# A change to a kernel

A Trainium2 kernel in raw Bass. Each change is traced through the code before it is run; then its result is given, and at the end why.

## The inputs

From the reference program:

~~~python
kernel_name = 'mk_adj_seq_d1_adj_r2_a7f8b7'
~~~

The reference program's inputs, by name, type and shape:

~~~text
x: float32 [8, 1024, 256]
adj: float32 [8, 1024, 1024]
L0_gnn_Wq: float32 [256, 256]
L0_gnn_bq: float32 [256]
L0_gnn_Wk: float32 [256, 256]
L0_gnn_bk: float32 [256]
L0_gnn_Wv: float32 [256, 256]
L0_gnn_bv: float32 [256]
L0_gnn_Wo: float32 [256, 256]
L0_gnn_bo: float32 [256]
L0_gnn_gamma: float32 [256]
L0_gnn_beta: float32 [256]
~~~

## The kernel

This version passes the check below.

~~~python
from contextlib import ExitStack
import concourse.bass as bass
from concourse import mybir
F32 = mybir.dt.float32
F32R = mybir.dt.float32r
ALU = mybir.AluOpType
ACT = mybir.ActivationFunctionType
P = 128
B, N, D, H = 8, 1024, 256, 8
DK = D // H
DC = D // P
SCALE = float(DK) ** -0.5
LN_EPS = 1e-05
ADJ_MIN = 1e-08
NEVER = 3.0e38
HALVES = 2
TOK = N // HALVES
TT = TOK // P
OUTS = 6
QT = 2
PAIR = QT * P
PAIRS = B * N // PAIR
PPB = N // PAIR
UNITS = H * QT
QUADS = 2
QH = H // QUADS
KT = N // P
HK = KT // 2
AHEAD = 2
LSLOTS = 4
GROUPS = P // DK
K_PART = [0, 1, 0, 1]
Q_PART = [0, 0, 1, 1]
PV_STEPS = {2: (0,), 3: (1,), 4: (2,), 5: (3,), 6: (4,), 7: (5,), 8: (6, 7)}
INV_STEP = 1
OUT_STEP = 10
RING = 3
USES = []
for _j in range(UNITS):
    USES.append(("a", _j))
    if _j % 8 == INV_STEP:
        USES.append(("inv", 1 - _j // 8))
    if _j - OUT_STEP in range(QT):
        USES.append(("out", _j - OUT_STEP))
    USES.append(("b", _j))
assert len(USES) % RING == 0 and (USES.index(("out", 1)) - USES.index(("out", 0))) == RING
SCALAR_TAKES_A = (6, 14)
def unit(j):
    return 2 * (j // 4) + j % 2, (j % 4) // 2
def evacuator(use):
    return "vector" if use[0] == "a" and use[1] not in SCALAR_TAKES_A else "scalar"
def evacuated(use, engine):
    return sum(x[0] in "ab" and evacuator(x) == engine for x in USES[:USES.index(use) + 1])
VECTOR_EVACS = evacuated(USES[-1], "vector")
SCALAR_EVACS = evacuated(USES[-1], "scalar")
def bank_of(use):
    return USES.index(use) % RING
def graph_attention(nc, x, xT, adj, wqT, wkT, wvT, woT, bq, bk, bv, bo, gamma, beta, out):
    x_rows = x.rearrange("b t d -> (b t) d")
    adj_rows = adj.rearrange("b q k -> (b q) k")
    out_rows = out.rearrange("b t d -> (b t) d")
    q_dram = nc.dram_tensor("q_parts", (2 * D, B * N), F32, kind="Internal").ap()
    k_dram = nc.dram_tensor("k_parts", (2 * D, B * N), F32, kind="Internal").ap()
    v_dram = nc.dram_tensor("v_scratch", (B * N, D), F32, kind="Internal").ap()
    q_store = q_dram.rearrange("(l m p) t -> p m l t", l=2, m=DC)
    k_store = k_dram.rearrange("(l m p) t -> p m l t", l=2, m=DC)
    with ExitStack() as ctx:
        def sb(name, shape, dt=F32, scope=ctx):
            return scope.enter_context(nc.sbuf_tensor(name, shape, dt))
        def sem(name):
            return ctx.enter_context(nc.semaphore(name))
        ident = sb("ident", [P, P])
        bq_col = sb("bq_col", [P, DC])
        bqs_col = sb("bqs_col", [P, DC])
        bk_col = sb("bk_col", [P, DC])
        bv_row = sb("bv_row", [P, D])
        bo_row = sb("bo_row", [P, D])
        gamma_row = sb("gamma_row", [P, D])
        beta_row = sb("beta_row", [P, D])
        wo = sb("wo", [P, DC, D])
        minus_half = sb("minus_half", [P, QT])
        k_stack = sb("k_stack", [P, H, N], F32R)
        q_stack = [sb(f"q_stack{q}", [P, QH, PAIR], F32R) for q in range(QUADS)]
        v_sb = sb("v_sb", [P, KT, D])
        adj_in = [sb(f"adj_in{t}", [P, N]) for t in range(QT)]
        log_adj = [sb(f"log_adj{t}", [P, N]) for t in range(QT)]
        neg_logits = [sb(f"neg_logits{s}", [P, N]) for s in range(LSLOTS)]
        neg_max = [sb(f"neg_max{s}", [P, 1]) for s in range(LSLOTS)]
        probs = [sb(f"probs{s}", [P, N]) for s in range(2)]
        row_sum = [sb(f"row_sum{q}", [P, QT, QH]) for q in range(QUADS)]
        inv_sum = [sb(f"inv_sum{q}", [P, QT, QH]) for q in range(QUADS)]
        inv_wide = [sb(f"inv_wide{q}", [P, QT, QH, DK]) for q in range(QUADS)]
        inv_bcast = [sb(f"inv_bcast{q}", [P, PAIR]) for q in range(QUADS)]
        attn_T = [sb(f"attn_T{q}", [P, PAIR]) for q in range(QUADS)]
        x_bo = sb("x_bo", [P, QT, D])
        resid = sb("resid", [P, QT, D])
        stats = sb("stats", [P, QT, 6])
        mean_var = sb("mean_var", [P, QT, 2])
        rstd = sb("rstd", [P, 2, QT])
        normed = sb("normed", [P, QT, D])
        with ExitStack() as early:
            w_raw = [sb(f"w_raw{i}", [P, DC, D], F32, early) for i in range(3)]
            w_hi = [sb(f"w_hi{i}", [P, DC, D], F32R, early) for i in range(3)]
            w_lo = [sb(f"w_lo{i}", [P, DC, D], F32R, early) for i in range(3)]
            xT_in = [sb(f"xT_in{h}", [P, DC, TOK], F32, early) for h in range(HALVES)]
            x_hi = [sb(f"x_hi{h}", [P, DC, TOK], F32R, early) for h in range(HALVES)]
            x_lo = [sb(f"x_lo{h}", [P, DC, TOK], F32R, early) for h in range(HALVES)]
            k_out = [sb(f"k_out{h}", [P, DC, 2, TOK], F32R, early) for h in range(HALVES)]
            q_out = [sb(f"q_out{h}", [P, DC, 2, TOK], F32R, early) for h in range(HALVES)]
            v_out = [sb(f"v_out{h}", [P, TT, D], F32, early) for h in range(HALVES)]
        probs_T = [sb(f"probs_T{q}", [P, QH, KT, PAIR]) for q in range(QUADS)]
        with nc.psum_tensor("proj", [P, OUTS, TOK], F32) as proj:
            pass
        score = [ctx.enter_context(nc.psum_tensor(f"score{s}", [P, N], F32)) for s in range(2)]
        ring = [ctx.enter_context(nc.psum_tensor(f"ring{s}", [P, TOK], F32)) for s in range(RING)]
        attn = ctx.enter_context(nc.psum_tensor("attn", [P, TOK], F32))
        weights_in = sem("weights_in")
        consts_in = sem("consts_in")
        ident_ready = sem("ident_ready")
        bias_scaled = sem("bias_scaled")
        w_hi_ready = sem("w_hi_ready")
        w_lo_ready = sem("w_lo_ready")
        xT_loaded = [sem(f"xT_loaded{h}") for h in range(HALVES)]
        x_hi_ready = sem("x_hi_ready")
        x_lo_ready = sem("x_lo_ready")
        proj_ready = sem("proj_ready")
        proj_hi_done = sem("proj_hi_done")
        proj_done = sem("proj_done")
        stored = [sem(f"stored{h}") for h in range(HALVES)]
        k_loaded = [sem(f"k_loaded{i}") for i in range(H // 2)]
        q_loaded = [sem(f"q_loaded{q}") for q in range(QUADS)]
        v_loaded = sem("v_loaded")
        adj_loaded = [sem(f"adj_loaded{t}") for t in range(QT)]
        x_loaded = sem("x_loaded")
        adj_clipped = sem("adj_clipped")
        log_adj_ready = sem("log_adj_ready")
        scores_ready = sem("scores_ready")
        logits_ready = sem("logits_ready")
        probs_ready = sem("probs_ready")
        half_a_ready = sem("half_a_ready")
        half_b_ready = sem("half_b_ready")
        vector_evac = sem("vector_evac")
        scalar_evac = sem("scalar_evac")
        inv_ready = sem("inv_ready")
        inv_widened = sem("inv_widened")
        pv_done = sem("pv_done")
        inv_broadcast = sem("inv_broadcast")
        inv_copied = sem("inv_copied")
        attn_ready = sem("attn_ready")
        out_proj_ready = sem("out_proj_ready")
        x_bo_ready = sem("x_bo_ready")
        resid_ready = sem("resid_ready")
        bn_step = sem("bn_step")
        stats_ready = sem("stats_ready")
        ln_step = sem("ln_step")
        normed_ready = sem("normed_ready")
        out_stored = sem("out_stored")
        def over_steps(eng, body):
            body(0, True, False)
            with eng.Fori(1, B - 1) as b:
                body(b, False, False)
            body(B - 1, False, True)
        def over_pairs(eng, body):
            body(0, False, True, True)
            with eng.Fori(1, PAIRS - 1) as g:
                body(g, True, True, True)
            body(PAIRS - 1, True, True, False)
            body(PAIRS, True, False, False)
        def at(eng, value):
            return value if isinstance(value, int) else eng.to_reg(value)
        block = ctx.enter_context(nc.Block())
        @block.sync
        def _(sp):
            for i, w in enumerate((wkT, wqT, wvT)):
                sp.dma_start(w_raw[i][:], w.rearrange("(c p) n -> p c n", p=P)).then_inc(weights_in, 16)
            def load_xT(b, h):
                sp.dma_start(xT_in[h][:], xT.rearrange("b (c p) t -> p b c t", p=P)
                             [:, bass.ds(b, 1), :, h * TOK:(h + 1) * TOK].rearrange("p o c t -> p (o c) t")).then_inc(xT_loaded[h], 16)
            for h in range(HALVES):
                load_xT(0, h)
            sp.dma_start(bq_col[:], bq).then_inc(consts_in, 16)
            sp.dma_start(bk_col[:], bk).then_inc(consts_in, 16)
            for row, vec in ((bv_row, bv), (bo_row, bo), (gamma_row, gamma), (beta_row, beta)):
                sp.dma_start(row[:], vec.partition_broadcast(P)).then_inc(consts_in, 16)
            sp.dma_start(wo[:], woT.rearrange("(c p) n -> p c n", p=P)).then_inc(consts_in, 16)
            def load_k(i, b):
                for gr in range(GROUPS):
                    row = K_PART[gr] * D + 2 * i * DK
                    sp.dma_start(k_stack[gr * DK:(gr + 1) * DK, 2 * i:2 * i + 2, :].bitcast(F32),
                                 k_dram[row:row + 2 * DK, bass.ds(b * N, N)]
                                 .rearrange("(h d) t -> d h t", h=2)).then_inc(k_loaded[i], 16)
            def load_q(q, g):
                for gr in range(GROUPS):
                    row = Q_PART[gr] * D + q * P
                    sp.dma_start(q_stack[q][gr * DK:(gr + 1) * DK, :, :].bitcast(F32),
                                 q_dram[row:row + P, bass.ds(g * PAIR, PAIR)]
                                 .rearrange("(h d) t -> d h t", h=QH)).then_inc(q_loaded[q], 16)
            def load_v(b):
                sp.dma_start(v_sb[:], v_dram[bass.ds(b * N, N), :]
                             .rearrange("(k p) d -> p k d", p=P)).then_inc(v_loaded, 16)
            def load_adj(t, g):
                sp.dma_start(adj_in[t][:], adj_rows[bass.ds(g * PAIR + t * P, P), :]).then_inc(adj_loaded[t], 16)
            def project(b, first, last):
                for h in range(HALVES):
                    n = HALVES * b + h
                    if not last:
                        sp.wait_ge(weights_in, 16 * 3)
                        sp.wait_ge(x_hi_ready, n + 1)
                        sp.wait_ge(x_lo_ready, n + 1)
                        load_xT(b + 1, h)
                    elif h == 0:
                        for t in range(QT):
                            load_adj(t, 0)
                    else:
                        for half in range(HALVES):
                            sp.wait_ge(stored[half], 16 * 5)
                        load_k(0, 0)
                        load_q(0, 0)
                    for dst, src, done in ((k_store, k_out[h], 2), (q_store, q_out[h], 4)):
                        count = at(sp, OUTS * n + done)
                        sp.wait_ge(weights_in, 16 * 3)
                        sp.wait_ge(proj_done, count)
                        for m in range(DC):
                            sp.dma_start(dst[:, m, :, bass.ds(n * TOK, TOK)],
                                         src[:, m].bitcast(F32)).then_inc(stored[h], 16)
                    count = at(sp, OUTS * n + OUTS)
                    sp.wait_ge(weights_in, 16 * 3)
                    sp.wait_ge(proj_done, count)
                    sp.dma_start(v_dram[bass.ds(n * TOK, TOK), :].rearrange("(k p) d -> p k d", p=P),
                                 v_out[h][:]).then_inc(stored[h], 16)
            over_steps(sp, project)
            for i in range(1, H // 2):
                load_k(i, 0)
            load_q(1, 0)
            load_v(0)
            for h in range(HALVES):
                sp.wait_ge(stored[h], 16 * 5 * B)
            for t in range(QT):
                count = at(sp, t + 1)
                sp.wait_ge(weights_in, 16 * 3)
                sp.wait_ge(log_adj_ready, count)
                load_adj(t, 1)
            def attend(g, batch, new_batch, last_of_batch, more, more_adj):
                if last_of_batch and more:
                    count = at(sp, UNITS * g + 4)
                    sp.wait_ge(weights_in, 16 * 3)
                    sp.wait_ge(scores_ready, count)
                    load_k(0, batch + 1)
                if more:
                    count = at(sp, UNITS * g + 8)
                    sp.wait_ge(weights_in, 16 * 3)
                    sp.wait_ge(scores_ready, count)
                    load_q(0, g + 1)
                    if last_of_batch:
                        load_k(1, batch + 1)
                if new_batch:
                    count = at(sp, QUADS * g)
                    sp.wait_ge(weights_in, 16 * 3)
                    sp.wait_ge(pv_done, count)
                    load_v(batch)
                if last_of_batch and more:
                    count = at(sp, UNITS * g + 12)
                    sp.wait_ge(weights_in, 16 * 3)
                    sp.wait_ge(scores_ready, count)
                    load_k(2, batch + 1)
                if not (isinstance(g, int) and g == 0):
                    count = at(sp, QT * g)
                    sp.wait_ge(weights_in, 16 * 3)
                    sp.wait_ge(resid_ready, count)
                sp.dma_start(x_bo[:], x_rows[bass.ds(g * PAIR, PAIR), :]
                             .rearrange("(s p) d -> p s d", p=P)).then_inc(x_loaded, 16)
                if more:
                    count = at(sp, UNITS * g + 16)
                    sp.wait_ge(weights_in, 16 * 3)
                    sp.wait_ge(scores_ready, count)
                    load_q(1, g + 1)
                    if last_of_batch:
                        load_k(3, batch + 1)
                if more_adj:
                    for t in range(QT):
                        count = at(sp, QT * g + QT + t + 1)
                        sp.wait_ge(weights_in, 16 * 3)
                        sp.wait_ge(log_adj_ready, count)
                        load_adj(t, g + 2)
                if not (isinstance(g, int) and g == 0):
                    store_out(g - 1)
            def store_out(g):
                count = at(sp, g + 1)
                sp.wait_ge(weights_in, 16 * 3)
                sp.wait_ge(normed_ready, count)
                sp.dma_start(out_rows[bass.ds(g * PAIR, PAIR), :].rearrange("(s p) d -> p s d", p=P),
                             normed[:]).then_inc(out_stored, 16)
            def batch_of_pairs(b, first, last):
                g = PPB * b
                attend(g, b, not first, False, True, True)
                attend(g + 1, b, False, False, True, True)
                attend(g + 2, b, False, False, True, not last)
                attend(g + 3, b, False, True, not last, not last)
            over_steps(sp, batch_of_pairs)
            store_out(PAIRS - 1)
            sp.wait_ge(out_stored, 16 * PAIRS)
        @block.tensor
        def _(pe):
            pe.wait_ge(w_hi_ready, 3)
            pe.wait_ge(w_lo_ready, 3)
            def project(b, first, last):
                for h in range(HALVES):
                    n = HALVES * b + h
                    pe.wait_ge(x_hi_ready, n + 1)
                    pe.wait_ge(x_lo_ready, n + 1)
                    for i, w in ((0, 0), (1, 0), (2, 1), (3, 1)):
                        if not (first and h == 0):
                            pe.wait_ge(proj_done, OUTS * (n - 1) + i + 1)
                        m = i % DC
                        terms = [(wp, xp, c) for c in range(DC)
                                 for wp, xp in ((w_hi, x_hi), (w_hi, x_lo), (w_lo, x_hi))]
                        for s, (wp, xp, c) in enumerate(terms):
                            mm = nc.tensor.matmul(proj[:, i, :], wp[w][:, c, m * P:(m + 1) * P], xp[h][:, c, :],
                                                  start=(s == 0), stop=(s == len(terms) - 1))
                        mm.then_inc(proj_ready, 1)
                    for i in (4, 5):
                        if not (first and h == 0):
                            pe.wait_ge(proj_done, OUTS * (n - 1) + i + 1)
                        for half in range(2):
                            t = 2 * (i - 4) + half
                            terms = [(xp, wp, c) for c in range(DC)
                                     for xp, wp in ((x_hi, w_hi), (x_lo, w_hi), (x_hi, w_lo))]
                            for s, (xp, wp, c) in enumerate(terms):
                                mm = nc.tensor.matmul(proj[:, i, half * D:(half + 1) * D],
                                                      xp[h][:, c, t * P:(t + 1) * P], wp[2][:, c, :],
                                                      start=(s == 0), stop=(s == len(terms) - 1))
                        mm.then_inc(proj_ready, 1)
            over_steps(pe, project)
            pe.wait_ge(proj_done, OUTS * HALVES * B)
            pe.wait_ge(ident_ready, 1)
            pe.wait_ge(consts_in, 16 * 7)
            def scores(g, j, first):
                head, t = unit(j)
                quad = j // 8
                if j % 8 == 0:
                    pe.wait_ge(q_loaded[quad], 16 * GROUPS * (g + 1))
                if j % 4 == 0:
                    pe.wait_ge(k_loaded[j // 4], 16 * GROUPS * ((g >> 2) + 1))
                if not (first and j < 2):
                    pe.wait_ge(logits_ready, UNITS * g + j - 1)
                for n in range(2):
                    mm = nc.tensor.matmul(score[j % 2][:, n * TOK:(n + 1) * TOK],
                                          q_stack[quad][:, head % QH, t * P:(t + 1) * P],
                                          k_stack[:, head, n * TOK:(n + 1) * TOK], start=True, stop=True)
                mm.then_inc(scores_ready, 1)
            def ring_free(g, use, first):
                i = USES.index(use)
                before = USES[(i - RING) % len(USES)]
                pairs_back = 1 if i < RING else 0
                if first and (pairs_back or before[0] == "out" or before == ("inv", 1)):
                    return
                if before[0] == "out":
                    pe.wait_ge(resid_ready, QT * (g - 1) + before[1] + 1)
                elif before[0] == "inv":
                    pe.wait_ge(inv_copied, QUADS * g + 1 - before[1])
                elif evacuator(before) == "vector":
                    pe.wait_ge(vector_evac, VECTOR_EVACS * (g - pairs_back) + evacuated(before, "vector"))
                else:
                    pe.wait_ge(scalar_evac, SCALAR_EVACS * (g - pairs_back) + evacuated(before, "scalar"))
            def transposes(g, j, half, first):
                use = ("ab"[half], j)
                ring_free(g, use, first)
                bank = ring[bank_of(use)]
                for k in range(HK):
                    kt = half * HK + k
                    mm = nc.tensor.transpose(bank[:, k * P:(k + 1) * P],
                                             probs[j % 2][:, kt * P:(kt + 1) * P], ident[:])
                mm.then_inc(half_b_ready if half else half_a_ready, 1)
            def values(g, quad, kts, first):
                if kts[0] == 0:
                    last = ("b", 8 * quad + 7)
                    pe.wait_ge(vector_evac, VECTOR_EVACS * g + evacuated(last, "vector"))
                    pe.wait_ge(scalar_evac, SCALAR_EVACS * g + evacuated(last, "scalar"))
                    pe.wait_ge(v_loaded, 16 * ((g >> 2) + 1))
                    if not (first and quad == 0):
                        pe.wait_ge(attn_ready, QUADS * g + quad)
                for kt in kts:
                    for hh in range(QH):
                        head = QH * quad + hh
                        mm = nc.tensor.matmul(attn[hh * DK:(hh + 1) * DK, 0:PAIR],
                                              v_sb[:, kt, head * DK:(head + 1) * DK],
                                              probs_T[quad][:, hh, kt, :], start=(kt == 0), stop=(kt == KT - 1))
                if kts[-1] == KT - 1:
                    mm.then_inc(pv_done, 1)
            def broadcast_inverse(g, quad):
                pe.wait_ge(inv_widened, QUADS * g + quad + 1)
                for t in range(QT):
                    mm = nc.tensor.matmul(ring[bank_of(("inv", quad))][:, t * P:(t + 1) * P],
                                          inv_wide[quad][:, t, :, :].rearrange("p h d -> p (h d)"),
                                          ident[:], start=True, stop=True)
                mm.then_inc(inv_broadcast, 1)
            def output_projection(g, t):
                if t == 0:
                    pe.wait_ge(attn_ready, QUADS * g + QUADS)
                for quad in range(QUADS):
                    mm = nc.tensor.matmul(ring[bank_of(("out", t))][:, 0:D], attn_T[quad][:, t * P:(t + 1) * P],
                                          wo[:, quad, :], start=(quad == 0), stop=(quad == QUADS - 1))
                mm.then_inc(out_proj_ready, 1)
            for j in range(AHEAD):
                scores(0, j, True)
            def attend(g, has_prev, has_cur, has_next):
                first = not has_prev
                if not has_cur:
                    pe.wait_ge(vector_evac, VECTOR_EVACS * g)
                    pe.wait_ge(scalar_evac, SCALAR_EVACS * g)
                for j in range(UNITS):
                    if has_cur:
                        if j + AHEAD < UNITS:
                            scores(g, j + AHEAD, first)
                        elif has_next:
                            scores(g + 1, j + AHEAD - UNITS, False)
                        pe.wait_ge(probs_ready, UNITS * g + j + 1)
                        transposes(g, j, 0, first)
                    if j == 0 and has_prev:
                        values(g - 1, 0, PV_STEPS[8], False)
                    if 2 <= j < 8 and has_prev:
                        values(g - 1, 1, PV_STEPS[j], False)
                    if j == 8 and has_prev:
                        values(g - 1, 1, PV_STEPS[8], False)
                    if j >= 10 and has_cur:
                        values(g, 0, PV_STEPS[j - 8], first)
                    if j == INV_STEP and has_prev:
                        if has_cur:
                            ring_free(g, ("inv", 1), False)
                        broadcast_inverse(g - 1, 1)
                    if j == 8 + INV_STEP and has_cur:
                        ring_free(g, ("inv", 0), first)
                        broadcast_inverse(g, 0)
                    if j - OUT_STEP in range(QT) and has_prev:
                        if has_cur or j > OUT_STEP:
                            ring_free(g, ("out", j - OUT_STEP), first)
                        output_projection(g - 1, j - OUT_STEP)
                    if has_cur:
                        transposes(g, j, 1, first)
            over_pairs(pe, attend)
        @block.scalar
        def _(act):
            nc.scalar.preload_act_table_set("natural_log_exp_and_others")
            for i in range(3):
                if i == 0:
                    act.wait_ge(weights_in, 16 * 3)
                nc.scalar.activation(w_hi[i][:], w_raw[i][:], ACT.Copy,
                                     scale=SCALE if i == 1 else 1.0).then_inc(w_hi_ready, 1)
            def split_x(b, h):
                n = HALVES * b + h
                act.wait_ge(xT_loaded[h], 16 * (b + 1))
                nc.scalar.activation(x_hi[h][:], xT_in[h][:], ACT.Copy).then_inc(x_hi_ready, 1)
            split_x(0, 0)
            act.wait_ge(consts_in, 16 * 7)
            act.wait_ge(bias_scaled, 1)
            def project(b, first, last):
                for h in range(HALVES):
                    n = HALVES * b + h
                    if h == 0 or not last:
                        if not (first and h == 0):
                            act.wait_ge(proj_ready, OUTS * n)
                        split_x(b + h, 1 - h)
                    if not first:
                        act.wait_ge(stored[h], 16 * 5 * b)
                    for i, (dst, bias) in enumerate(((k_out, bk_col), (k_out, bk_col), (q_out, bqs_col), (q_out, bqs_col))):
                        act.wait_ge(proj_ready, OUTS * n + i + 1)
                        m = i % DC
                        nc.scalar.activation(dst[h][:, m, 0, :], proj[:, i, :], ACT.Identity,
                                             bias=bias[:, m:m + 1]).then_inc(proj_hi_done, 1)
            over_steps(act, project)
            def log_adjacency(g, t):
                act.wait_ge(adj_clipped, QT * g + t + 1)
                nc.scalar.activation(log_adj[t][:], adj_in[t][:], ACT.Ln).then_inc(log_adj_ready, 1)
            def exponential(g, j):
                head, t = unit(j)
                act.wait_ge(logits_ready, UNITS * g + j + 1)
                nc.scalar.activation(probs[j % 2][:], neg_logits[j % LSLOTS][:], ACT.Exp,
                                     bias=neg_max[j % LSLOTS][:], scale=-1.0,
                                     accum_out=row_sum[j // 8][:, t, head % QH:head % QH + 1]
                                     ).then_inc(probs_ready, 1)
            for t in range(QT):
                log_adjacency(0, t)
            exponential(0, 0)
            for h in range(HALVES):
                act.wait_ge(stored[h], 16 * 5 * B)
            def copy_inverse(g, quad):
                act.wait_ge(inv_broadcast, QUADS * g + quad + 1)
                nc.scalar.copy(inv_bcast[quad][:], ring[bank_of(("inv", quad))][:, 0:PAIR]).then_inc(inv_copied, 1)
            def attend(g, has_prev, has_cur, has_next):
                for j in range(UNITS):
                    if has_next and j == 12:
                        act.wait_ge(logits_ready, UNITS * g + 14)
                        log_adjacency(g + 1, 0)
                    if has_next and j == 14:
                        act.wait_ge(logits_ready, UNITS * g + 16)
                        log_adjacency(g + 1, 1)
                    if has_cur:
                        if j + 1 < UNITS:
                            exponential(g, j + 1)
                        elif has_next:
                            exponential(g + 1, 0)
                        head, t = unit(j)
                        if j % 8 == 0 and has_prev:
                            act.wait_ge(pv_done, QUADS * g + j // 8 - 1)
                    if j == INV_STEP and has_prev:
                        copy_inverse(g - 1, 1)
                    if j == 8 + INV_STEP and has_cur:
                        copy_inverse(g, 0)
                    if has_cur:
                        for half in range(2):
                            use = ("ab"[half], j)
                            if evacuator(use) == "scalar":
                                act.wait_ge(half_b_ready if half else half_a_ready, UNITS * g + j + 1)
                                nc.scalar.copy(probs_T[j // 8][:, head % QH, half * HK:(half + 1) * HK, t * P:(t + 1) * P],
                                               ring[bank_of(use)][:, :].rearrange("p (k q) -> p k q", k=HK)
                                               ).then_inc(scalar_evac, 1)
            over_pairs(act, attend)
        @block.vector
        def _(dve):
            for i in range(3):
                dve.wait_ge(w_hi_ready, i + 1)
                nc.vector.scalar_tensor_tensor(w_lo[i][:], w_raw[i][:], SCALE if i == 1 else 1.0,
                                               w_hi[i][:].bitcast(F32), ALU.mult, ALU.subtract).then_inc(w_lo_ready, 1)
            def split_x(b, h):
                n = HALVES * b + h
                dve.wait_ge(x_hi_ready, n + 1)
                nc.vector.tensor_tensor(x_lo[h][:], xT_in[h][:], x_hi[h][:].bitcast(F32),
                                        ALU.subtract).then_inc(x_lo_ready, 1)
            split_x(0, 0)
            dve.wait_ge(consts_in, 16 * 7)
            nc.vector.tensor_scalar(bqs_col[:], bq_col[:], SCALE, None, ALU.mult).then_inc(bias_scaled, 1)
            dve.wait_ge(bias_scaled, 1)
            def project(b, first, last):
                for h in range(HALVES):
                    n = HALVES * b + h
                    if h == 0 or not last:
                        if not (first and h == 0):
                            dve.wait_ge(proj_ready, OUTS * n)
                        split_x(b + h, 1 - h)
                    if not first:
                        dve.wait_ge(stored[h], 16 * 5 * b)
                    for i, (dst, bias) in enumerate(((k_out, bk_col), (k_out, bk_col), (q_out, bqs_col), (q_out, bqs_col))):
                        dve.wait_ge(proj_hi_done, 4 * n + i + 1)
                        m = i % DC
                        nc.vector.scalar_tensor_tensor(dst[h][:, m, 1, :], proj[:, i, :], bias[:, m:m + 1],
                                                       dst[h][:, m, 0, :].bitcast(F32), ALU.add,
                                                       ALU.subtract).then_inc(proj_done, 1)
                    for i in (4, 5):
                        dve.wait_ge(proj_ready, OUTS * n + i + 1)
                        t = 2 * (i - 4)
                        nc.vector.tensor_tensor(v_out[h][:, t:t + 2, :],
                                                proj[:, i, :].rearrange("p (s d) -> p s d", s=2),
                                                bv_row[:].unsqueeze(1).broadcast_to([P, 2, D]),
                                                ALU.add).then_inc(proj_done, 1)
            over_steps(dve, project)
            def logits(g, j):
                head, t = unit(j)
                if j in (0, 2):
                    dve.wait_ge(log_adj_ready, QT * g + t + 1)
                count = at(dve, UNITS * g + j + 1)
                dve.wait_ge(bias_scaled, 1)
                dve.wait_ge(scores_ready, count)
                nc.vector.tensor_tensor_reduce(neg_logits[j % LSLOTS][:], score[j % 2][:], log_adj[t][:], -1.0,
                                               NEVER, ALU.add, ALU.min,
                                               neg_max[j % LSLOTS][:]).then_inc(logits_ready, 1)
            for j in range(AHEAD):
                logits(0, j)
            for h in range(HALVES):
                dve.wait_ge(stored[h], 16 * 5 * B)
            def inverse(g, quad):
                dve.wait_ge(probs_ready, UNITS * g + 8 * quad + 8)
                nc.vector.reciprocal(inv_sum[quad][:], row_sum[quad][:]).then_inc(inv_ready, 1)
            def normalise(g, quad):
                dve.wait_ge(pv_done, QUADS * g + quad + 1)
                dve.wait_ge(inv_copied, QUADS * g + quad + 1)
                nc.vector.tensor_tensor(attn_T[quad][:], attn[:, 0:PAIR], inv_bcast[quad][:],
                                        ALU.mult).then_inc(attn_ready, 1)
            def residual(g, t, first):
                dve.wait_ge(out_proj_ready, QT * g + t + 1)
                if t == 0:
                    dve.wait_ge(x_bo_ready, g + 1)
                    if not first:
                        dve.wait_ge(normed_ready, g)
                nc.vector.tensor_tensor(resid[:, t, :], ring[bank_of(("out", t))][:, 0:D], x_bo[:, t, :],
                                        ALU.add).then_inc(resid_ready, 1)
            def statistics(g):
                for t in range(QT):
                    dve.wait_ge(resid_ready, QT * g + t + 1)
                    nc.vector.bn_stats(stats[:, t, :], resid[:, t, :]).then_inc(bn_step, 1)
                count = at(dve, QT * g + QT)
                dve.wait_ge(bias_scaled, 1)
                dve.wait_ge(bn_step, count)
                for t in range(QT):
                    nc.vector.bn_aggr(mean_var[:, t, :], stats[:, t, :]).then_inc(stats_ready, 1)
            def attend(g, has_prev, has_cur, has_next):
                for j in range(UNITS):
                    if has_cur:
                        if j + AHEAD < UNITS:
                            logits(g, j + AHEAD)
                        elif has_next:
                            logits(g + 1, j + AHEAD - UNITS)
                    if has_cur:
                        head, t = unit(j)
                        for half in range(2):
                            use = ("ab"[half], j)
                            if j % 8 == 0 and has_prev and half == 0:
                                dve.wait_ge(pv_done, QUADS * g + j // 8 - 1)
                            if evacuator(use) == "vector":
                                dve.wait_ge(half_b_ready if half else half_a_ready, UNITS * g + j + 1)
                                nc.vector.tensor_copy(probs_T[j // 8][:, head % QH, half * HK:(half + 1) * HK, t * P:(t + 1) * P],
                                                      ring[bank_of(use)][:, :].rearrange("p (k q) -> p k q", k=HK)
                                                      ).then_inc(vector_evac, 1)
                    if j == 0 and has_prev:
                        normalise(g - 1, 0)
                    if j == 8 and has_prev:
                        normalise(g - 1, 1)
                    if j % 8 == 7 and has_cur:
                        inverse(g, j // 8)
                    if j - OUT_STEP in range(QT) and has_prev:
                        residual(g - 1, j - OUT_STEP, isinstance(g, int) and g == 1)
                    if j == OUT_STEP + QT and has_prev:
                        statistics(g - 1)
            over_pairs(dve, attend)
        @block.gpsimd
        def _(pool):
            nc.gpsimd.memset(ident[:], 0.0).then_inc(ln_step, 1)
            pool.wait_ge(ln_step, 1)
            nc.gpsimd.affine_select(out=ident[:], in_=ident[:], compare_op=ALU.not_equal, fill=1.0, base=0,
                                    pattern=[[-1, P]], channel_multiplier=1).then_inc(ident_ready, 1)
            nc.gpsimd.memset(minus_half[:], -0.5).then_inc(ln_step, 1)
            pool.wait_ge(ln_step, 2)
            pool.wait_ge(consts_in, 16 * 7)
            def clip(g):
                for t in range(QT):
                    count = at(pool, 16 * (g + 1))
                    pool.wait_ge(consts_in, 16 * 7)
                    pool.wait_ge(adj_loaded[t], count)
                    nc.gpsimd.tensor_scalar(adj_in[t][:], adj_in[t][:], ADJ_MIN, None, ALU.max).then_inc(adj_clipped, 1)
            clip(0)
            def layer_norm(g, first):
                steps = 4
                base = 2 + steps * g
                count = at(pool, QT * g + QT)
                pool.wait_ge(consts_in, 16 * 7)
                pool.wait_ge(stats_ready, count)
                nc.gpsimd.tensor_scalar(rstd[:, 0, :], mean_var[:, :, 1], LN_EPS, None, ALU.add).then_inc(ln_step, 1)
                pool.wait_ge(ln_step, base + 1)
                nc.gpsimd.tensor_tensor(rstd[:, 1, :], rstd[:, 0, :], minus_half[:], ALU.pow).then_inc(ln_step, 1)
                if not first:
                    pool.wait_ge(out_stored, 16 * g)
                count = at(pool, base + 2)
                pool.wait_ge(consts_in, 16 * 7)
                pool.wait_ge(ln_step, count)
                for t in range(QT):
                    ins = nc.gpsimd.tensor_scalar(normed[:, t, :], resid[:, t, :], mean_var[:, t, 0:1], rstd[:, 1, t:t + 1],
                                                  ALU.subtract, ALU.mult)
                ins.then_inc(ln_step, 1)
                pool.wait_ge(ln_step, base + 3)
                nc.gpsimd.tensor_tensor(normed[:], normed[:], gamma_row[:].unsqueeze(1).broadcast_to([P, QT, D]),
                                        ALU.mult).then_inc(ln_step, 1)
                pool.wait_ge(ln_step, base + 4)
                nc.gpsimd.tensor_tensor(normed[:], normed[:], beta_row[:].unsqueeze(1).broadcast_to([P, QT, D]),
                                        ALU.add).then_inc(normed_ready, 1)
            def widen(g, quad):
                count = at(pool, QUADS * g + quad + 1)
                pool.wait_ge(consts_in, 16 * 7)
                pool.wait_ge(inv_ready, count)
                nc.gpsimd.tensor_copy(inv_wide[quad][:], inv_sum[quad][:].unsqueeze(3)
                                      .broadcast_to([P, QT, QH, DK])).then_inc(inv_widened, 1)
            def attend(g, has_prev, has_cur, has_next):
                if has_next:
                    clip(g + 1)
                if has_cur:
                    widen(g, 0)
                if has_prev:
                    layer_norm(g - 1, isinstance(g, int) and g == 1)
                if has_cur:
                    pool.wait_ge(x_loaded, 16 * (g + 1))
                    nc.gpsimd.tensor_tensor(x_bo[:], x_bo[:], bo_row[:].unsqueeze(1).broadcast_to([P, QT, D]),
                                            ALU.add).then_inc(x_bo_ready, 1)
                    widen(g, 1)
            over_pairs(pool, attend)
def kernel(x, adj, L0_gnn_Wq, L0_gnn_bq, L0_gnn_Wk, L0_gnn_bk, L0_gnn_Wv, L0_gnn_bv, L0_gnn_Wo, L0_gnn_bo,
           L0_gnn_gamma, L0_gnn_beta):
    import numpy as np
    import concourse.bacc as bacc
    from concourse.bass_utils import run_bass_kernel_spmd
    nc = bacc.Bacc("TRN2", target_bir_lowering=False, num_devices=1)
    arrays = {
        "x": x, "xT": np.swapaxes(x, 1, 2), "adj": adj,
        "wqT": np.transpose(L0_gnn_Wq), "wkT": np.transpose(L0_gnn_Wk),
        "wvT": np.transpose(L0_gnn_Wv), "woT": np.transpose(L0_gnn_Wo),
        "bq": np.transpose(np.reshape(L0_gnn_bq, (DC, P))), "bk": np.transpose(np.reshape(L0_gnn_bk, (DC, P))), "bv": L0_gnn_bv, "bo": L0_gnn_bo,
        "gamma": L0_gnn_gamma, "beta": L0_gnn_beta,
    }
    arrays = {name: np.ascontiguousarray(a) for name, a in arrays.items()}
    args = {name: nc.dram_tensor(name, a.shape, mybir.dt.from_np(a.dtype), kind="ExternalInput").ap()
            for name, a in arrays.items()}
    out = nc.dram_tensor("out", x.shape, F32, kind="ExternalOutput").ap()
    graph_attention(nc, out=out, **args)
    r = run_bass_kernel_spmd(nc, [arrays], core_ids=[0])
    return r.results[0]["out"]
~~~

## The check

Each version is built for the chip and then run in the instruction-level simulator with its race detector on. The run must end, and the outputs must be finite and agree with the reference within bounds. A version can fail by a data race, a semaphore race, a deadlock, NaN or inf, wrong values, a read of memory that it has not written, or a refusal by the build. The simulator fills memory that was never written with NaN and refuses most reads of bytes that still belong to an earlier tile. The race detector takes semaphore waits and drains, with what follows from them, as order. Queue order serves between TensorE's matmuls and transposes, except in the row-tile case below; on another engine it does not order a compute instruction's write after an earlier compute instruction's read, whatever the distance. It also counts as data races, when nothing orders them, two engines on one PSUM bank and 32-partition quadrant, reads included; two matmuls from different row tiles of one tiling mode into one bank and quadrant; and two Pool instructions in which different Q7 cores both read or both write the same 16 partitions, the cores being counted from each operand's start partition. A wait on an engine's compute instruction covers its earlier compute instructions. Most reads of SBUF or PSUM bytes last written under another tensor's name are refused, padding included.

## Change 1, to the kernel above

~~~diff
--- before.py
+++ after.py
@@ -31,20 +31,21 @@
 GROUPS = P // DK
 K_PART = [0, 1, 0, 1]
 Q_PART = [0, 0, 1, 1]
-PV_STEPS = {2: (0,), 3: (1,), 4: (2,), 5: (3,), 6: (4,), 7: (5,), 8: (6, 7)}
-INV_STEP = 1
+HALF = UNITS // QUADS
+PV_STEPS = {1: (0,), 2: (1,), 3: (2,), 4: (3, 4), 5: (5,), 6: (6,), 7: (7,)}
+INV_STEP = 5
 OUT_STEP = 10
 RING = 3
 USES = []
 for _j in range(UNITS):
     USES.append(("a", _j))
-    if _j % 8 == INV_STEP:
-        USES.append(("inv", 1 - _j // 8))
+    if _j % HALF == INV_STEP:
+        USES.append(("inv", 1 - _j // HALF))
     if _j - OUT_STEP in range(QT):
         USES.append(("out", _j - OUT_STEP))
     USES.append(("b", _j))
 assert len(USES) % RING == 0 and (USES.index(("out", 1)) - USES.index(("out", 0))) == RING
-SCALAR_TAKES_A = (6, 14)
+SCALAR_TAKES_A = (1, 8)
 def unit(j):
     return 2 * (j // 4) + j % 2, (j % 4) // 2
 def evacuator(use):
@@ -81,7 +82,7 @@
         minus_half = sb("minus_half", [P, QT])
         k_stack = sb("k_stack", [P, H, N], F32R)
         q_stack = [sb(f"q_stack{q}", [P, QH, PAIR], F32R) for q in range(QUADS)]
-        v_sb = sb("v_sb", [P, KT, D])
+        v_sb = [sb(f"v_sb{q}", [P, KT, P]) for q in range(QUADS)]
         adj_in = [sb(f"adj_in{t}", [P, N]) for t in range(QT)]
         log_adj = [sb(f"log_adj{t}", [P, N]) for t in range(QT)]
         neg_logits = [sb(f"neg_logits{s}", [P, N]) for s in range(LSLOTS)]
@@ -129,7 +130,7 @@
         stored = [sem(f"stored{h}") for h in range(HALVES)]
         k_loaded = [sem(f"k_loaded{i}") for i in range(H // 2)]
         q_loaded = [sem(f"q_loaded{q}") for q in range(QUADS)]
-        v_loaded = sem("v_loaded")
+        v_loaded = [sem(f"v_loaded{q}") for q in range(QUADS)]
         adj_loaded = [sem(f"adj_loaded{t}") for t in range(QT)]
         x_loaded = sem("x_loaded")
         adj_clipped = sem("adj_clipped")
@@ -195,9 +196,9 @@
                     sp.dma_start(q_stack[q][gr * DK:(gr + 1) * DK, :, :].bitcast(F32),
                                  q_dram[row:row + P, bass.ds(g * PAIR, PAIR)]
                                  .rearrange("(h d) t -> d h t", h=QH)).then_inc(q_loaded[q], 16)
-            def load_v(b):
-                sp.dma_start(v_sb[:], v_dram[bass.ds(b * N, N), :]
-                             .rearrange("(k p) d -> p k d", p=P)).then_inc(v_loaded, 16)
+            def load_v(q, b):
+                sp.dma_start(v_sb[q][:], v_dram[bass.ds(b * N, N), q * P:(q + 1) * P]
+                             .rearrange("(k p) d -> p k d", p=P)).then_inc(v_loaded[q], 16)
             def load_adj(t, g):
                 sp.dma_start(adj_in[t][:], adj_rows[bass.ds(g * PAIR + t * P, P), :]).then_inc(adj_loaded[t], 16)
             def project(b, first, last):
@@ -232,7 +233,8 @@
             for i in range(1, H // 2):
                 load_k(i, 0)
             load_q(1, 0)
-            load_v(0)
+            for q in range(QUADS):
+                load_v(q, 0)
             for h in range(HALVES):
                 sp.wait_ge(stored[h], 16 * 5 * B)
             for t in range(QT):
@@ -241,6 +243,11 @@
                 sp.wait_ge(log_adj_ready, count)
                 load_adj(t, 1)
             def attend(g, batch, new_batch, last_of_batch, more, more_adj):
+                if new_batch:
+                    count = at(sp, QUADS * g - 1)
+                    sp.wait_ge(weights_in, 16 * 3)
+                    sp.wait_ge(pv_done, count)
+                    load_v(0, batch)
                 if last_of_batch and more:
                     count = at(sp, UNITS * g + 4)
                     sp.wait_ge(weights_in, 16 * 3)
@@ -257,7 +264,7 @@
                     count = at(sp, QUADS * g)
                     sp.wait_ge(weights_in, 16 * 3)
                     sp.wait_ge(pv_done, count)
-                    load_v(batch)
+                    load_v(1, batch)
                 if last_of_batch and more:
                     count = at(sp, UNITS * g + 12)
                     sp.wait_ge(weights_in, 16 * 3)
@@ -336,8 +343,8 @@
             pe.wait_ge(consts_in, 16 * 7)
             def scores(g, j, first):
                 head, t = unit(j)
-                quad = j // 8
-                if j % 8 == 0:
+                quad = j // HALF
+                if j % HALF == 0:
                     pe.wait_ge(q_loaded[quad], 16 * GROUPS * (g + 1))
                 if j % 4 == 0:
                     pe.wait_ge(k_loaded[j // 4], 16 * GROUPS * ((g >> 2) + 1))
@@ -371,21 +378,20 @@
                     mm = nc.tensor.transpose(bank[:, k * P:(k + 1) * P],
                                              probs[j % 2][:, kt * P:(kt + 1) * P], ident[:])
                 mm.then_inc(half_b_ready if half else half_a_ready, 1)
-            def values(g, quad, kts, first):
-                if kts[0] == 0:
-                    last = ("b", 8 * quad + 7)
+            def values(g, quad, kt, first):
+                if kt in (0, HK):
+                    last = ("b" if kt else "a", HALF * quad + HALF - 1)
                     pe.wait_ge(vector_evac, VECTOR_EVACS * g + evacuated(last, "vector"))
                     pe.wait_ge(scalar_evac, SCALAR_EVACS * g + evacuated(last, "scalar"))
-                    pe.wait_ge(v_loaded, 16 * ((g >> 2) + 1))
+                if kt == 0:
+                    pe.wait_ge(v_loaded[quad], 16 * ((g >> 2) + 1))
                     if not (first and quad == 0):
                         pe.wait_ge(attn_ready, QUADS * g + quad)
-                for kt in kts:
-                    for hh in range(QH):
-                        head = QH * quad + hh
-                        mm = nc.tensor.matmul(attn[hh * DK:(hh + 1) * DK, 0:PAIR],
-                                              v_sb[:, kt, head * DK:(head + 1) * DK],
-                                              probs_T[quad][:, hh, kt, :], start=(kt == 0), stop=(kt == KT - 1))
-                if kts[-1] == KT - 1:
+                for hh in range(QH):
+                    mm = nc.tensor.matmul(attn[hh * DK:(hh + 1) * DK, 0:PAIR],
+                                          v_sb[quad][:, kt, hh * DK:(hh + 1) * DK],
+                                          probs_T[quad][:, hh, kt, :], start=(kt == 0), stop=(kt == KT - 1))
+                if kt == KT - 1:
                     mm.then_inc(pv_done, 1)
             def broadcast_inverse(g, quad):
                 pe.wait_ge(inv_widened, QUADS * g + quad + 1)
@@ -416,19 +422,16 @@
                             scores(g + 1, j + AHEAD - UNITS, False)
                         pe.wait_ge(probs_ready, UNITS * g + j + 1)
                         transposes(g, j, 0, first)
-                    if j == 0 and has_prev:
-                        values(g - 1, 0, PV_STEPS[8], False)
-                    if 2 <= j < 8 and has_prev:
-                        values(g - 1, 1, PV_STEPS[j], False)
-                    if j == 8 and has_prev:
-                        values(g - 1, 1, PV_STEPS[8], False)
-                    if j >= 10 and has_cur:
-                        values(g, 0, PV_STEPS[j - 8], first)
+                    for kt in PV_STEPS.get(j % HALF, ()):
+                        if j < HALF and has_prev:
+                            values(g - 1, 1, kt, False)
+                        if j >= HALF and has_cur:
+                            values(g, 0, kt, first)
                     if j == INV_STEP and has_prev:
                         if has_cur:
                             ring_free(g, ("inv", 1), False)
                         broadcast_inverse(g - 1, 1)
-                    if j == 8 + INV_STEP and has_cur:
+                    if j == HALF + INV_STEP and has_cur:
                         ring_free(g, ("inv", 0), first)
                         broadcast_inverse(g, 0)
                     if j - OUT_STEP in range(QT) and has_prev:
@@ -476,7 +479,7 @@
                 act.wait_ge(logits_ready, UNITS * g + j + 1)
                 nc.scalar.activation(probs[j % 2][:], neg_logits[j % LSLOTS][:], ACT.Exp,
                                      bias=neg_max[j % LSLOTS][:], scale=-1.0,
-                                     accum_out=row_sum[j // 8][:, t, head % QH:head % QH + 1]
+                                     accum_out=row_sum[j // HALF][:, t, head % QH:head % QH + 1]
                                      ).then_inc(probs_ready, 1)
             for t in range(QT):
                 log_adjacency(0, t)
@@ -491,7 +494,7 @@
                     if has_next and j == 12:
                         act.wait_ge(logits_ready, UNITS * g + 14)
                         log_adjacency(g + 1, 0)
-                    if has_next and j == 14:
+                    if has_next and j == 15:
                         act.wait_ge(logits_ready, UNITS * g + 16)
                         log_adjacency(g + 1, 1)
                     if has_cur:
@@ -500,18 +503,18 @@
                         elif has_next:
                             exponential(g + 1, 0)
                         head, t = unit(j)
-                        if j % 8 == 0 and has_prev:
-                            act.wait_ge(pv_done, QUADS * g + j // 8 - 1)
+                        if j % HALF == 0 and has_prev:
+                            act.wait_ge(pv_done, QUADS * g + j // HALF - 1)
                     if j == INV_STEP and has_prev:
                         copy_inverse(g - 1, 1)
-                    if j == 8 + INV_STEP and has_cur:
+                    if j == HALF + INV_STEP and has_cur:
                         copy_inverse(g, 0)
                     if has_cur:
                         for half in range(2):
                             use = ("ab"[half], j)
                             if evacuator(use) == "scalar":
                                 act.wait_ge(half_b_ready if half else half_a_ready, UNITS * g + j + 1)
-                                nc.scalar.copy(probs_T[j // 8][:, head % QH, half * HK:(half + 1) * HK, t * P:(t + 1) * P],
+                                nc.scalar.copy(probs_T[j // HALF][:, head % QH, half * HK:(half + 1) * HK, t * P:(t + 1) * P],
                                                ring[bank_of(use)][:, :].rearrange("p (k q) -> p k q", k=HK)
                                                ).then_inc(scalar_evac, 1)
             over_pairs(act, attend)
@@ -603,19 +606,19 @@
                         head, t = unit(j)
                         for half in range(2):
                             use = ("ab"[half], j)
-                            if j % 8 == 0 and has_prev and half == 0:
-                                dve.wait_ge(pv_done, QUADS * g + j // 8 - 1)
+                            if j % HALF == 0 and has_prev and half == 0:
+                                dve.wait_ge(pv_done, QUADS * g + j // HALF - 1)
                             if evacuator(use) == "vector":
                                 dve.wait_ge(half_b_ready if half else half_a_ready, UNITS * g + j + 1)
-                                nc.vector.tensor_copy(probs_T[j // 8][:, head % QH, half * HK:(half + 1) * HK, t * P:(t + 1) * P],
+                                nc.vector.tensor_copy(probs_T[j // HALF][:, head % QH, half * HK:(half + 1) * HK, t * P:(t + 1) * P],
                                                       ring[bank_of(use)][:, :].rearrange("p (k q) -> p k q", k=HK)
                                                       ).then_inc(vector_evac, 1)
                     if j == 0 and has_prev:
                         normalise(g - 1, 0)
                     if j == 8 and has_prev:
                         normalise(g - 1, 1)
-                    if j % 8 == 7 and has_cur:
-                        inverse(g, j // 8)
+                    if j % HALF == HALF - 1 and has_cur:
+                        inverse(g, j // HALF)
                     if j - OUT_STEP in range(QT) and has_prev:
                         residual(g - 1, j - OUT_STEP, isinstance(g, int) and g == 1)
                     if j == OUT_STEP + QT and has_prev:
~~~

### Trace

1. The diff, in order.
 - Constants: `HALF` = 8, new `PV_STEPS`, `INV_STEP` 1 to 5, `SCALAR_TAKES_A` (1, 8); these move ring banks and evacuation counts.
 - `v_sb` becomes two [128, 8, 128] tensors; `v_loaded` becomes two semaphores.
 - `load_v(q, b)` loads column half q; both halves are loaded up front; `load_v(0, batch)` moves to the top of sync's `attend` behind pv_done 2g-1; `load_v(1, batch)` stays behind 2g.
 - PE: `values` takes one kt, waits at kt 0 and 4, and is spread over j%8 = 1..7; the inverse broadcasts move to j = 5 and 13.
 - ACT: the second `log_adjacency` moves from j 14 to 15; `copy_inverse` moves to 5 and 13.
 - DVE: only 8 spelled as `HALF`.

2. USES by index: a0 0, b0 1, a1 2, b1 3, a2 4, b2 5, a3 6, b3 7, a4 8, b4 9, a5 10, inv1 11, b5 12, a6 13, b6 14, a7 15, b7 16, a8 17, b8 18, a9 19, b9 20, a10 21, out0 22, b10 23, a11 24, out1 25, b11 26, a12 27, b12 28, a13 29, inv0 30, b13 31, a14 32, b14 33, a15 34, b15 35. The length is 36, and out1 minus out0 is 3, so the assert holds. Vector evacuates 14 and scalar 18, as before in total.

3. Does the first pair reuse a bank unguarded? `ring_free` returns early for b6 (before is inv1) and b12 (before is out1). The bank of b6 is 2, really last used by a4. PE has already waited, at a6 (13), for a5's vector evacuation, and a4 is an earlier vector evacuation. The bank of b12 is 1, last used by a9 on vector; a12 (27) waited for a11 on vector. Neither a4, a5, a9 nor a11 is in (1, 8). Both are closed by these in-order counts.

4. A middle pair: inv1 waits for a4, and b6 waits for inv_copied 2g, which is `copy_inverse(g-1, 1)`. inv0 waits for a12; b14 waits for inv_copied 2g+1. out0 waits for a9, out1 for resid_ready 2g-1, b12 for 2g. b2 waits for a1 on scalar: b0, a1 count 2, and ACT issues b0, a1, b1. b9 waits for a8: eight b's, a1 and a8 count 10, matching ACT's order. In the trip g = 32, PE first waits for all evacuations; inv1 is in bank 2, out0 and out1 in bank 1 with the resid wait between. The banks close.

5. Does `values` read probs_T too early? kt 0..3 touch only the "a" halves. The wait at kt 0 is for counts through a7 (or a15), covering every "a" of that quad, scalar's a1 or a8 included. kt 4 waits through b7 or b15. PV_STEPS gives kt 0, 1, 2, (3, 4), 5, 6, 7: every kt once and in order, start at 0, stop at 7. The four heads write attn quadrants 0..3, each its own group.

6. Is probs_T overwritten while read? Quad 0 of g-1 ends at PE j=15 with pv_done 2g-1; ACT and DVE wait for that at j=0 of g. Quad 1 of g-1 ends at j=7 with 2g; both wait for 2g at j=8 before a8 or b8. The DVE wait stands outside the evacuator test, so scalar taking a8 loses nothing.

7. The attn bank: quad 1 of g-1 starts at j=1 after attn_ready 2g-1, `normalise(g-1, 0)` in DVE's j=0. Quad 0 of g starts at j=9 after attn_ready 2g, `normalise(g-1, 1)` in DVE's j=8. The latter needs pv_done 2g (PE j=7) and inv_copied 2g (PE and ACT j=5). All these precede PE j=9, so no cycle. DVE's j=8 also needs scores(10), which PE issues at its j=8.

8. Could the later broadcasts hang? PE j=5 needs inv_widened 2g, the end of Pool's trip g-1, fed by DVE `inverse(g-1, 1)`. ACT at j=5 has issued exponential 6, whose scores left PE at j=4, and evacuated b4. PE j=13 needs inv_widened 2g+1, from `inverse(g, 0)` at DVE j=7 and `clip(g+1)`. That clip needs adjacency g+1, loaded by sync in trip g-1 after log_adj_ready 2g+2, issued by ACT at j=15 of g-1. No later PE step is required.

9. Buffers of the inverse: is `inv_wide[0]` rewritten while PE reads it? `inverse(g, 0)` waits for probs_ready 16g+8, exponential 7, issued after ACT's `copy_inverse(g-1, 0)`, which waited for inv_broadcast. So inv_ready carries the order to Pool. For quad 1, exponential 15 is after ACT j=5. The same chain covers `inv_sum`. `inv_bcast[0]` at j=13 follows attn_ready 2g through PE; `inv_bcast[1]` at j=5 follows attn_ready 2g-1. attn_T: `normalise(g, 0)` waits for pv_done 2g+1, posted by PE at j=15, after the projection of g-1 at j=10 and 11.

10. Moved logarithm: `log_adjacency(g+1, 1)` at j=15 still waits for logits_ready 16g+16, past the last reader of log_adj[1], unit 15. Its consumer is logits(g+1, 2) in DVE's next trip, which waits for 2g+4. exponential(g+1, 0) needs only logits(g+1, 0) with log_adj[0], from j=12. Sync's `load_adj(1, g+2)` waits for the same count.

11. V loads: `load_v(0, batch)` at pv_done 2g-1 follows `values(g-1, 0)`, the last reader of v_sb[0] in the old batch. `load_v(1, batch)` at 2g follows `values(g-1, 1)`. Does the new early wait stall sync in a cycle? PE's finish of pair g-1 needs q and k of pair g, already loaded in sync's trip g-1, and normalise and evacuations, which ask nothing later of sync. `values(g, 0)` at j=9 waits for v_loaded[0] 16(b+1), each increment from one DMA not overlapping its predecessor, so the count is unambiguous. The Trainium skill's DMA page says the full count means landed data. Columns q*128 + hh*32 equal head*32.

12. Batch 0: both v loads follow stored[half] >= 80, which covers rows 0..1023. v_sb lies outside `early`, its bytes total 8 KiB as before. The last trip uses values(31, 1), with v_loaded[1] at 16·8 = 128, met by the eighth load.

13. Probs and row sums: exponential j+1 follows ACT's wait for half_b_ready of j-1, since every b remains on scalar. row_sum readers at j=7 and 15 precede the logits that release its rewriting.

14. Forecast: no fault found. The riskiest access is first-pair b6 over a4's bank, closed by a6's wait for a5's vector evacuation; next is the early reload of v_sb[0], closed by `count = at(sp, QUADS * g - 1)`. The version should pass.

Verdict before the run: it passes the check (chance of passing: 93 in 100).

### Result

The version passed the check.

## Why change 1 passed

A near version failed with a data race:

~~~text
PsumBankConflict: PSUM bank conflict (core 0): DVE READ(attn) and the earlier PE WRITE(attn) both use PSUM bank 7, partitions 0-31, and nothing orders them: the earlier instruction is PE instruction #973 and engine DVE is only synchronized with PE instructions through #972.
Prior Instruction I-1503 :  PE Matmult wait:S[attn_ready]>=R[PE_tmp_1500] out=[dt.float32@attn_set+256:[[512, 32], [1, 256]]] in=[dt.float32@probs_T1_set:[[8192, 128], [1, 256]], dt.float32@v_sb1_set:[[1024, 128], [1, 32]]] start_tensor_calc=True stop_tensor_calc=False tile_size=(128, 32) tile_position=(0, 0) 
[cut]
~~~

From that version to this one:

~~~diff
--- before.py
+++ after.py
@@ -33,7 +33,7 @@
 Q_PART = [0, 0, 1, 1]
 HALF = UNITS // QUADS
+PV_STEPS = {1: (0,), 2: (1,), 3: (2,), 4: (3, 4), 5: (5,), 6: (6,), 7: (7,)}
 INV_STEP = 5
 OUT_STEP = 10
-assert HALF == KT
 RING = 3
 USES = []
@@ -386,8 +386,8 @@
                 if kt == 0:
                     pe.wait_ge(v_loaded[quad], 16 * ((g >> 2) + 1))
-                    if not first:
-                        pe.wait_ge(attn_ready, QUADS * g + quad - 1)
+                    if not (first and quad == 0):
+                        pe.wait_ge(attn_ready, QUADS * g + quad)
                 for hh in range(QH):
-                    mm = nc.tensor.matmul(attn[hh * DK:(hh + 1) * DK, quad * PAIR:(quad + 1) * PAIR],
+                    mm = nc.tensor.matmul(attn[hh * DK:(hh + 1) * DK, 0:PAIR],
                                           v_sb[quad][:, kt, hh * DK:(hh + 1) * DK],
                                           probs_T[quad][:, hh, kt, :], start=(kt == 0), stop=(kt == KT - 1))
@@ -423,8 +423,9 @@
                         pe.wait_ge(probs_ready, UNITS * g + j + 1)
                         transposes(g, j, 0, first)
-                    if j < HALF and has_prev:
-                        values(g - 1, 1, j, isinstance(g, int) and g == 1)
-                    if j >= HALF and has_cur:
-                        values(g, 0, j - HALF, first)
+                    for kt in PV_STEPS.get(j % HALF, ()):
+                        if j < HALF and has_prev:
+                            values(g - 1, 1, kt, False)
+                        if j >= HALF and has_cur:
+                            values(g, 0, kt, first)
                     if j == INV_STEP and has_prev:
                         if has_cur:
@@ -576,5 +577,5 @@
                 dve.wait_ge(pv_done, QUADS * g + quad + 1)
                 dve.wait_ge(inv_copied, QUADS * g + quad + 1)
-                nc.vector.tensor_tensor(attn_T[quad][:], attn[:, quad * PAIR:(quad + 1) * PAIR], inv_bcast[quad][:],
+                nc.vector.tensor_tensor(attn_T[quad][:], attn[:, 0:PAIR], inv_bcast[quad][:],
                                         ALU.mult).then_inc(attn_ready, 1)
             def residual(g, t, first):
~~~

The easiest place to break is the shared `attn` bank, now used at j = 1..7 and 9..15. `values(g-1, 1, 0, False)` waits for `attn_ready` 2g-1, the increment of `normalise(g-1, 0)`. `values(g, 0, 0, first)` waits for 2g, that of `normalise(g-1, 1)`. The line is `pe.wait_ge(attn_ready, QUADS * g + quad)`. It stood in the passing kernel and is kept.

The near version split `attn` by columns, `quad * PAIR`, and waited for one increment less, `QUADS * g + quad - 1`. Its message shows a PE matmul at `attn_set+256` reading `probs_T1` and `v_sb1`, so quad 1, unordered with a DVE read of `attn` in bank 7, partitions 0-31. The DVE instruction is not printed; it is likely `normalise(g-1, 0)` reading columns 0 to 255. Disjoint columns do not help. The message and the Trainium skill's PSUM page agree on the deciding rule: two engines must be ordered per bank and 32-partition quadrant, whatever the addresses. That page measured the collision as a real error on trn2; the near version on a chip is not run.

Starting at j = 1, after DVE has `normalise` in its j = 0, leaves seven slots for eight key tiles, hence `(3, 4)`. Removing the wait alone from this version is not run.

The trace in hindsight. The forecast was right. Step 7 decided it: it tied quad 1's start to `attn_ready` 2g-1 and quad 0's to 2g, each matched to its `normalise`. Recounted: the 36 entries of USES, 14 vector and 18 scalar evacuations, scalar counts 2 for a1 and 10 for a8, `log_adj_ready` 2g+4, and `v_loaded[1]` 128 all agree with the code. Step 14 ranked b6 over a4's bank as riskiest, while the near run points to `attn`. The pass settles, for the simulator, the cycle doubts of steps 7, 8 and 11.

To carry over. When matmul steps are moved closer to another engine's read of the same PSUM bank, check that the first matmul waits for the last read of that bank and quadrant, even where the two use disjoint columns.
